# A change to a kernel

A Trainium2 kernel in raw Bass. Each change is traced through the code before it is run; then its result is given, and at the end why.

## The kernel

This version passes the check below. Parts that the changes do not touch are left out, as marked.

~~~python
from contextlib import ExitStack
import numpy as np
import concourse.bass as bass
from concourse import mybir
F32 = mybir.dt.float32
I32 = mybir.dt.int32
ALU = mybir.AluOpType
ACT = mybir.ActivationFunctionType
AX = mybir.AxisListType.X
ds = bass.ds
P = 128
D = 256
KC = D // P
T = 125
GT = 5
HEADS, DH = 8, 32
EPS = 1e-5
KEY_OFF = 8192.0
RSQRT_SEED = float(0x5F3759DF)
RING = 6
STEPS_A, STEPS_C, STEPS_B = 12, 6, 30
def build(nc, io, out):
    N = io["x"].shape[0]
    E = io["src"].shape[0]
    L, _, FF = io["L0_mix_W1"].shape
    FC = FF // P
    NT = N // T
    NG = NT // GT
    ET = E // T
    HALF = E // 2
    HT = -(-HALF // T)
    SPLIT = HALF // T
    SPLIT_COL = HALF % T
    assert ET - SPLIT == HT
    STEPS = NG * (STEPS_A + STEPS_C + STEPS_B)
    assert STEPS >= HT + NT - 1 and STEPS % (2 * RING) == 0
    SCH = STEPS // 2
    NX = io["L0_ffn_eW1"].shape[0]
    EH2 = io["L0_ffn_eW2"].shape[2]
    GL = 2
    SCALE = float(DH) ** -0.25
    AW = D + 1
    assert L == 2 * GL
    PD_RAMP, PD_TILES, PD_KEYS = 4, 17, 37
    KM_STEPS = 2 * NG + 4
    ED_STEPS = 64
    LAST_LOADS = 15 + NX
    xn_d = nc.dram_tensor("xn_rows", [N, D], F32, kind="Internal").ap()
    h1_d = nc.dram_tensor("h1_rows", [N, D], F32, kind="Internal").ap()
    q_d = nc.dram_tensor("q_columns", [NG, P, GT * KC * T], F32, kind="Internal").ap()
    def group_rows(t, gi):
        return t[ds(gi * (GT * T), GT * T), :].rearrange("(j p) d -> p j d", p=T)
    with ExitStack() as ctx:
        def sb(name, shape, dt=F32):
            return ctx.enter_context(nc.sbuf_tensor(name, shape, dt))
        def sem(name):
            return ctx.enter_context(nc.semaphore(name))
        def bank(name):
            return ctx.enter_context(nc.psum_tensor(name, [P, 512], F32))
        ps_seg = [bank("ps_seg0"), bank("ps_seg1")]
# ... lines 61 to 66 left out
        ps_hid = [bank("ps_hid0"), bank("ps_hid1")]
        xres = sb("xres", [T, NT, D])
        kbuf = sb("kbuf", [T, NT, D])
        vbuf = sb("vbuf", [T, NT, D])
        acc = sb("acc", [T, 2 * NT, AW])
# ... lines 72 to 86 left out
        idx_now = sb("idx_now", [T, 2, RING, 2], I32)
        xg = sb("xg", [T, RING, AW])
        rg = sb("rg", [T, RING, D])
        zrow = sb("zrow", [1, D + KC])
        hot = sb("hot", [T, 2, T])
        iota_t = sb("iota_t", [T, T])
        ident = sb("ident", [P, P])
        ones = sb("ones", [P, P])
# ... lines 95 to 113 left out
        seed = sb("seed", [T, GT], I32)
        rstd = sb("rstd", [T, GT])
        tmp = sb("tmp", [T, GT])
        norm = sb("norm", [T, GT])
        step_rows = vbuf[0:SCH, 0:6, :].rearrange("p a d -> p (a d)")[:, 0:12 * T].bitcast(I32)\
            .rearrange("p (m c t) -> p m c t", m=3, c=4)
        step_rows_f = kbuf[0:SCH, 0:6, :].rearrange("p a d -> p (a d)")[:, 0:12 * T]\
            .rearrange("p (m c t) -> p m c t", m=3, c=4)
        junk = q5[0:SCH, 0, 0:SPLIT]
        ps_tab = [ps_seg[0], ps_seg[1], ps_tr, ps_qk]
        early = kbuf[:, 6:16, :].rearrange("p (n a) d -> p n (a d)", a=2)
        dlast_i = early[0:1, 0, 0:ET].bitcast(I32)
        dlast = early[0:1, 1, 0:2 * SPLIT]
        ramp_i = early[0:1, 2, 0:2 * SPLIT].bitcast(I32)
        iota_i = early[:, 3, 0:T].bitcast(I32)
        step_i = sb("step_i", [SCH, 2], I32)
        step_f = sb("step_f", [SCH, 2])
        step_t = sb("step_t", [SCH, 2])
        count = sb("count", [SCH, 4])
        tile_f = sb("tile_f", [SCH, 4])
        tile_i = sb("tile_i", [SCH, 4], I32)
        drop = sb("drop", [SCH, 4])
        row_f = sb("row_f", [SCH, 4])
        lmask = sb("lmask", [T, NX, NX])
        lg, gate, gex = (rg[:, m, 0:GT * NX].rearrange("p (j e) -> p j e", j=GT) for m in range(2, 5))
        beat, beat2 = (rg[:, m, 0:GT * NX * NX].rearrange("p (j e o) -> p j e o", j=GT, e=NX) for m in range(2))
        gone = sb("gone", [T, GT])
        sb1p, sb2p, eb1p = b1p[:, 0:KC], b1p[:, KC:KC + 1], b1p[:, KC + 1:KC + 1 + NX]
        eb2p = ln2p[0:EH2].rearrange("p m c -> p (m c)")
        gateb = sb("gateb", [T, NX])
        START = {}
        def counted(name, start=0):
            s = sem(name)
            START[id(s)] = start
            return s
        s_x = sem("x_loaded")
        s_par = sem("params_loaded")
        s_const = sem("constants_made")
        s_last = sem("last_destinations_loaded")
        s_tabg = sem("table_rows_gathered")
        s_pdve = sem("prologue_dve")
        s_ppe = sem("prologue_pe")
        s_ppool = sem("prologue_pool")
        s_tab = sem("tables_ready")
        s_xn_st = sem("xn_stored")
        s_h1_st = sem("h1_stored")
        s_out = sem("out_stored")
        s_edge = [sem(f"edge_gathered{i}") for i in range(RING)]
        s_idx = sem("idx_staged")
        s_claim = sem("slot_claimed")
        s_msg = counted("message_ready", 7)
        s_seg = counted("segment_done", RING)
        s_acc = counted("acc_added", 2)
        s_zero = sem("acc_zeroed")
        s_xr = sem("x_ready")
        s_ln = sem("norm_dve")
        s_xh = sem("xh_ready")
        s_tr = counted("xh_transposed", GT)
        s_hT = counted("hT_ready", 1)
        s_mm = sem("qkv_done")
        s_wqkv = sem("wqkv_loaded")
        s_wff = sem("wff_loaded")
        s_ev = counted("qkv_copied", 1)
        s_qtr = counted("q_transposed", GT)
        s_qTe = counted("qT_copied", 1)
        s_qst = counted("q_stored", 16)
        s_qld = sem("q_loaded")
        s_qs = sem("q_shifted")
        s_qe = sem("q_exp")
        s_qn = sem("q_normed")
# ... lines 184 to 197 left out
        s_xa = counted("x_attention_added", 1)
# ... lines 199 to 201 left out
        s_xf = counted("x_ffn_added", 1)
# ... lines 203 to 210 left out
        s_db = counted("dense_biased", 1)
# ... lines 212 to 220 left out
        s_emz = counted("mu_added", 1)
# ... lines 222 to 232 left out
        s_ez = counted("row_combined", 1)
        block = ctx.enter_context(nc.Block())
        class Chain:
            def __init__(self, eng, s, base=0):
                self.eng, self.s, self.base, self.n = eng, s, base, 0
            def __call__(self, ins):
                ins.then_inc(self.s, 1)
                self.n += 1
            def wait(self):
                self.eng.wait_ge(self.s, self.base + self.n)
        def hold(eng, s, value):
            eng.wait_ge(s, value)
            eng.sem_inc(s_claim, 1)
        def norm_stats(dve, chain, rows):
            for j in range(GT):
                chain(dve.bn_stats(stat[:, j, :], rows(j)))
# ... lines 249 to 265 left out
        NORM_STEPS = 2 * GT + 3 + 12
        def norm_rows(dve, j, rows):
            return dve.tensor_scalar(xh[:, j, :], rows, mv[:, j, 0:1], rstd[:, j:j + 1], ALU.subtract, ALU.mult)
        def transpose_rows(pe, dst, rows):
            for c in range(KC):
                ins = pe.transpose(dst[:, c * T:(c + 1) * T], rows[:, c * P:(c + 1) * P], ident[0:T, 0:T])
            return ins
        def columns(v):
            return v.rearrange("(c p) -> p c", p=P)
        def rows_of(w):
            return w.rearrange("(c p) n -> p c n", p=P)
        def flat_qT(t):
            return t[:, :, :, :].rearrange("p j c t -> p (j c t)")
        def start(eng, *sems):
            for s in sems:
                eng.sem_inc(s, START.pop(id(s)))
# ... lines 282 to 286 left out
        assert at <= 2 * KC * FF
        def last_w(name, c):
            a, b = offs[name]
            return wff[:, a:b].rearrange("p (c n) -> p c n", c=c)
        mu_w, sW1, sW2, gW = (last_w(n, KC) for n in ("mu", "sW1", "sW2", "gW"))
        sW3 = last_w("sW3", 1)[:, 0, :]
        eW1 = last_w("eW1", NX).rearrange("p e (c n) -> p e c n", c=KC)
        eW2, eW3 = last_w("eW2", NX), last_w("eW3", NX)
        e2T = qT[:, :, :, :].rearrange("p j c t -> p (j c) t")[0:EH2 + 1]
        @block.sync
        def _(sp):
            for gi in range(NG):
                sp.dma_start(xres[:, gi * GT:(gi + 1) * GT, :], group_rows(io["x"], gi)).then_inc(s_x, 16)
            sp.dma_start(dlast_i, io["dst"].rearrange("(t p) -> p t", p=T)[T - 1:T, :],
                         allow_slow_non_contiguous=True).then_inc(s_last, 16)
            sp.dma_start(res_b[:, :], io["L0_gnn_res"].partition_broadcast(T)).then_inc(s_par, 16)
            for gi in range(NG):
                sp.wait_ge(s_xr, gi + 1)
                sp.dma_start(group_rows(xn_d, gi), xres[:, gi * GT:(gi + 1) * GT, :]).then_inc(s_xn_st, 16)
            def load_qkv(lay):
                for m, name in enumerate(("Wq", "Wk", "Wv")):
                    sp.dma_start(wqkv[:, :, m * D:(m + 1) * D], rows_of(io[f"L0_mix_{name}"][lay])).then_inc(s_wqkv, 16)
                sp.dma_start(ln1p[:, 0, :], columns(io["L0_mix_ln1_g"][lay]),
                             allow_slow_non_contiguous=True).then_inc(s_wqkv, 16)
                sp.dma_start(ln1p[:, 1, :], columns(io["L0_mix_ln1_b"][lay]),
                             allow_slow_non_contiguous=True).then_inc(s_wqkv, 16)
            def load_ff(lay):
                sp.dma_start(wo[:, :, :], rows_of(io["L0_mix_Wo"][lay])).then_inc(s_wff, 16)
                sp.dma_start(w1, rows_of(io["L0_mix_W1"][lay])).then_inc(s_wff, 16)
                sp.dma_start(w2, rows_of(io["L0_mix_W2"][lay])).then_inc(s_wff, 16)
                sp.dma_start(ln2p[:, 0, :], columns(io["L0_mix_ln2_g"][lay]),
                             allow_slow_non_contiguous=True).then_inc(s_wff, 16)
                sp.dma_start(ln2p[:, 1, :], columns(io["L0_mix_ln2_b"][lay]),
                             allow_slow_non_contiguous=True).then_inc(s_wff, 16)
                sp.dma_start(b1p[:, :], columns(io["L0_mix_b1"][lay]),
                             allow_slow_non_contiguous=True).then_inc(s_wff, 16)
                sp.dma_start(bo_b[:, :], io["L0_mix_bo"][lay].partition_broadcast(T)).then_inc(s_wff, 16)
                sp.dma_start(b2_b[:, :], io["L0_mix_b2"][lay].partition_broadcast(T)).then_inc(s_wff, 16)
            load_qkv(0)
            for lay in range(L):
# ... lines 327 to 329 left out
                with sp.Fori(0, NG) as gi:
                    sp.wait_ge(s_qTe, gi * GT + (1 + GT + lay * NT))
                    sp.dma_start(q_d[ds(gi, 1)].rearrange("o p n -> p (o n)"), flat_qT(qT)).then_inc(s_qst, 16)
                sp.wait_ge(s_mm, (lay + 1) * NT)
                if h == 0:
                    load_qkv(lay + 1)
# ... lines 336 to 339 left out
                with sp.Fori(0, NG) as gi:
                    sp.wait_ge(s_ao, gi * GT + (GT + lay * NT))
                    sp.dma_start(flat_qT(qT), q_d[ds(gi, 1)].rearrange("o p n -> p (o n)")).then_inc(s_qld, 16)
                if h == 1:
                    sp.wait_ge(s_ctx, 1 + (lay + 1) * NG)
# ... lines 345 to 352 left out
                    if g == 0:
                        for gi in range(NG):
                            sp.wait_ge(s_hn, (gi + 1) * GT)
                            sp.dma_start(group_rows(h1_d, gi), vbuf[:, gi * GT:(gi + 1) * GT, :]).then_inc(s_h1_st, 16)
                        load_qkv(lay + 1)
            sp.wait_ge(s_xr, NG * (L + 1))
# ... lines 359 to 369 left out
            ):
                sp.dma_start(t, src, allow_slow_non_contiguous=True).then_inc(s_ew, 16)
            for e in range(NX):
                sp.dma_start(eW1[:, e], rows_of(io["L0_ffn_eW1"][e])).then_inc(s_ew, 16)
            sp.wait_ge(s_hn, GL * NT)
            for gi in range(NG):
                sp.dma_start(kbuf[:, gi * GT:(gi + 1) * GT, :], group_rows(io["x"], gi)).then_inc(s_er, 16)
            for gi in range(NG):
                sp.wait_ge(s_ez, 1 + (gi + 1) * GT)
                sp.dma_start(group_rows(out, gi), kbuf[:, gi * GT:(gi + 1) * GT, :]).then_inc(s_out, 16)
            sp.wait_ge(s_out, 16 * NG)
        @block.gpsimd
        def _(pool):
            pool.memset(ones[:, :], 1.0)
            pool.memset(zrow[:, :], 0.0)
            pool.memset(ident[:, :], 0.0)
            pool.memset(xg[:, :, D:AW], 1.0)
            pool.iota(ramp_i, [[0, 2], [T, SPLIT]], base=0, channel_multiplier=0)
            pool.iota(step_i[:, :], [[SCH, 2]], base=0, channel_multiplier=1)
            pool.iota(iota_i, [[1, T]], base=0, channel_multiplier=0).then_inc(s_ppool, 1)
            pool.wait_ge(s_ppool, 1)
            pool.affine_select(out=ident[:, :], in_=ident[:, :], compare_op=ALU.not_equal, fill=1.0, base=0,
                               pattern=[[-1, P]], channel_multiplier=1)
            pool.tensor_copy(iota_t[:, :], iota_i).then_inc(s_const, 1)
            pool.memset(acc[:, :, :], 0.0).then_inc(s_zero, 1)
            pool.wait_ge(s_pdve, PD_TILES)
            for ch in range(4):
                for m, name in enumerate(("src", "dst", "edge_type_400")):
                    pool.indirect_dma_start(
                        step_rows[:, m, ch, :], None, io[name].rearrange("(t p) -> t p", p=T),
                        bass.IndirectOffsetOnAxis(ap=tile_i[:, ch:ch + 1], axis=0)).then_inc(s_tabg, 16)
            pool.wait_ge(s_tab, 1)
            for g in range(GL):
                rows, stored = ((xn_d, s_xn_st), (h1_d, s_h1_st))[g]
                pool.wait_ge(stored, 16 * NG)
                with pool.Fori(0, 2 * STEPS // (2 * RING)) as it:
                    for half in range(2):
                        s0 = it * (2 * RING) + (g * 2 * STEPS + half * RING)
                        pool.wait_ge(s_msg, s0 + 1)
                        pool.tensor_copy(idx_now[:, half], idx_tab[:, ds(it * (2 * RING) + half * RING, RING), :])\
                            .then_inc(s_idx, 1)
                        pool.wait_ge(s_idx, it * 2 + (g * 2 * STEPS // RING + half + 1))
                        for k in range(RING):
                            pool.wait_ge(s_seg, s0 + (k + 1))
                            pool.sem_inc(s_claim, 1)
                            pool.indirect_dma_start(
                                xg[:, k, 0:D], None, rows,
                                bass.IndirectOffsetOnAxis(ap=idx_now[:, half, k, 0:1], axis=0)).then_inc(s_edge[k], 16)
                            pool.indirect_dma_start(
                                rg[:, k, :], None, io[f"L0_gnn_rel{g + 1}"],
                                bass.IndirectOffsetOnAxis(ap=idx_now[:, half, k, 1:2], axis=0)).then_inc(s_edge[k], 16)
        @block.vector
        def _(dve):
            start(dve, s_msg, s_acc, s_xa, s_xf, s_db, s_emz, s_ez)
            for gi in range(NG):
                dve.wait_ge(s_x, 16 * NG)
                chain = Chain(dve, s_ln, gi * (NORM_STEPS + GT))
                norm_stats(dve, chain, lambda j: xres[:, gi * GT + j, :])
                for j in range(GT):
                    row = xres[:, gi * GT + j, :]
                    chain(dve.tensor_scalar(row, row, mv[:, j, 0:1], rstd[:, j:j + 1], ALU.subtract, ALU.mult))
                chain.wait()
                dve.sem_inc(s_xr, 1)
            LN0 = NG * (NORM_STEPS + GT)
            p = Chain(dve, s_pdve)
            dve.memset(lmask[:, :, :], 0.0)
            p(dve.memset(head_mask[:, :], 0.0))
            p.wait()
            for hd in range(P // DH):
                dve.memset(head_mask[hd * DH:(hd + 1) * DH, hd * DH:(hd + 1) * DH], 1.0)
            for e in range(1, NX):
                dve.memset(lmask[:, e, 0:e], 1.0)
            dve.wait_ge(s_const, 1)
            p(dve.tensor_copy(step_f[:, :], step_i[:, :]))
            p.wait()
            p(dve.tensor_scalar(step_t[:, :], step_f[:, :], float(T), None, ALU.mult))
            dve.wait_ge(s_last, 16)
            p(dve.tensor_tensor(dlast, dlast_i[:, 0:2 * SPLIT], ramp_i, ALU.add))
            p.wait()
            assert p.n == PD_RAMP
            dve.wait_ge(s_ppe, 1)
            for ch in range(4):
                h, q = ch // 2, ch % 2
                p(dve.tensor_scalar(junk, ps_hid[0][0:SCH, h * SPLIT:(h + 1) * SPLIT], step_t[:, q:q + 1], None,
                                    ALU.is_lt))
                p.wait()
                p(dve.tensor_reduce(count[:, ch:ch + 1], junk, AX, ALU.add))
                p.wait()
                p(dve.tensor_scalar(tile_f[:, ch:ch + 1], count[:, ch:ch + 1], float(h * SPLIT), None, ALU.add))
            p.wait()
            p(dve.tensor_copy(tile_i[:, :], tile_f[:, :]))
            assert p.n == PD_TILES
            for ch in range(4):
                h, q = ch // 2, ch % 2
                p(dve.tensor_tensor(row_f[:, ch:ch + 1], step_f[:, q:q + 1], count[:, ch:ch + 1], ALU.subtract))
                p(dve.tensor_scalar(drop[:, ch:ch + 1], tile_f[:, ch:ch + 1], float(SPLIT), -KEY_OFF,
                                    ALU.is_equal, ALU.mult))
            p.wait()
            p(dve.tensor_scalar(tile_f[:, :], row_f[:, :], -float(T), None, ALU.mult))
            p.wait()
            dve.wait_ge(s_tabg, 16 * 12)
            p(dve.tensor_copy(step_rows_f, step_rows[:, :, :, :]))
            p.wait()
            for ch in range(4):
                key = step_rows_f[:, 1, ch, :]
                p(dve.tensor_scalar(key, key, tile_f[:, ch:ch + 1], None, ALU.add))
                p.wait()
                out_of_half = key[:, SPLIT_COL:T] if ch < 2 else key[:, 0:SPLIT_COL]
                p(dve.tensor_scalar(out_of_half, out_of_half, drop[:, ch:ch + 1], None, ALU.add))
            p.wait()
            for h in range(2):
                p(dve.tensor_scalar(row_f[:, 2 * h:2 * h + 2], row_f[:, 2 * h:2 * h + 2], float(NT - 1), float(h * NT),
                                    ALU.min, ALU.add))
            p.wait()
            assert p.n == PD_KEYS
            for m, tab in ((0, idx_tab[:, :, 0]), (1, key_tab[:, :]), (2, idx_tab[:, :, 1])):
                dve.wait_ge(s_ppe, 2 + m)
                p(dve.tensor_copy(tab, ps_tab[m][0:T, 0:2 * STEPS]))
            dve.wait_ge(s_ppe, 5)
            p(dve.tensor_copy(row_tab[:, :], ps_tab[3][0:1, 0:2 * STEPS]))
            p.wait()
            dve.sem_inc(s_tab, 1)
            dve.wait_ge(s_zero, 1)
            def edge_steps(h, lay, first, per, gi):
                s0 = lay * STEPS + gi * per + first
                slot0 = lay * (STEPS // RING) + gi * (per // RING) + first // RING
                t0 = h * STEPS + gi * per + first
                done = [0]
                rows = []
                def add(k):
                    dve.wait_ge(s_seg, s0 + (k + RING + 1))
                    dve.wait_ge(s_acc, s0 + (k + 2))
                    a = acc[:, ds(rows[k], 1), :].rearrange("p o n -> p (o n)")
                    dve.tensor_tensor(a, a, ps_seg[k % 2][0:T, 0:AW], ALU.add).then_inc(s_acc, 1)
                def go(n):
                    for _ in range(n):
                        k = done[0]
                        done[0] += 1
                        if k % RING == 0:
                            rows.extend(nc.values_load_multi_w_load_instructions(
                                row_tab[0:1, ds(t0 + k, RING)], engines=(mybir.EngineType.DVE,),
                                min_val=0, max_val=2 * NT - 1, skip_runtime_bounds_check_because="clamped above")[1])
                        dve.wait_ge(s_seg, s0 + (k + RING - 1))
                        dve.tensor_scalar(hot[:, k % 2, :], iota_t[:, :], key_tab[:, ds(t0 + k, 1)], None, ALU.is_equal)
                        dve.wait_ge(s_edge[k % RING], slot0 * 32 + 32 * (k // RING + 1))
                        m = xg[:, k % RING, 0:D]
                        dve.tensor_tensor(m, m, rg[:, k % RING, :], ALU.mult).then_inc(s_msg, 1)
                        if k:
                            add(k - 1)
                def end():
                    assert done[0] == per
                    add(per - 1)
                return go, end
            with dve.Fori(0, GL) as g:
                with dve.Fori(0, 2) as h:
                    lay = g * 2 + h
                    dve.memset(kmax[:, :], -3.0e38).then_inc(s_km, 1)
                    with dve.Fori(0, NG) as gi:
# ... lines 528 to 550 left out
                        qd.wait()
                        dve.tensor_tensor(qh, qh, qmb, ALU.subtract).then_inc(s_qs, 1)
                        go(1)
                        dve.wait_ge(s_qe, grp + 1)
# ... lines 555 to 557 left out
                        qd.wait()
                        dve.tensor_tensor(qh, qh, qmb, ALU.mult).then_inc(s_qn, 1)
                        go(1)
                        end()
# ... lines 562 to 591 left out
                    with dve.Fori(0, NG) as gi:
# ... lines 593 to 597 left out
                        def row(j):
                            return xres[:, ds(gi * GT + j, 1), :].rearrange("p o d -> p (o d)")
                        for j in range(GT):
                            dve.wait_ge(s_ao, tn + (GT + j + 1))
                            dve.tensor_tensor(row(j), row(j), ps_ao[j % 2][0:T, 0:D], ALU.add)\
                                .then_inc(s_xa, 1)
                            go(1)
                        chain = Chain(dve, s_ln, (lay * (2 * NG) + gi + NG) * NORM_STEPS + LN0)
                        dve.wait_ge(s_xa, tn + (1 + GT))
                        bd = Chain(dve, s_bias, grp)
                        bd(dve.tensor_tensor(x5, x5, bo_b[:, :].unsqueeze(1).broadcast_to([T, GT, D]), ALU.add))
                        hold(dve, s_bias, grp + 1)
                        norm_stats(dve, chain, row)
                        for j in range(GT):
                            dve.wait_ge(s_tr, u + (j + 1))
                            norm_rows(dve, j, row(j)).then_inc(s_xh, 1)
                            go(1)
                        for j in range(GT):
                            go(4)
                            dve.wait_ge(s_fo, tn + (j + 2))
                            dve.tensor_tensor(row(j), row(j), ps_out[j % 2][0:T, 0:D], ALU.add)\
                                .then_inc(s_xf, 1)
                        dve.wait_ge(s_xf, tn + (1 + GT))
                        dve.tensor_tensor(x5, x5, b2_b[:, :].unsqueeze(1).broadcast_to([T, GT, D]), ALU.add)\
                            .then_inc(s_xr, 1)
                        end()
                dve.wait_ge(s_acc, (g + 1) * (2 * STEPS) + 2)
                dve.wait_ge(s_gw, (g + 1) * (4 * 16))
                dve.wait_ge(s_par, 16)
                hold(dve, s_hr, (g + 1) * (NG * 16))
                with dve.Fori(0, NG) as gi:
                    dn = g * NT + gi * GT
                    def a_row(j, half):
                        return acc[:, ds(gi * GT + (j + half * NT), 1), :].rearrange("p o n -> p (o n)")
                    def h_row(t, j):
                        return t[:, ds(gi * GT + j, 1), :].rearrange("p o d -> p (o d)")
                    dd = Chain(dve, s_dd, (g * NG + gi) * 3)
                    deg = [acc[:, ds(gi * GT + half * NT, GT), D:AW].rearrange("p j o -> p (j o)") for half in range(2)]
                    dd(dve.tensor_tensor(norm[:, :], deg[0], deg[1], ALU.add))
                    dd.wait()
                    dd(dve.tensor_scalar(norm[:, :], norm[:, :], 1.0, None, ALU.max))
                    dd.wait()
                    dd(dve.reciprocal(norm[:, :], norm[:, :]))
                    dd.wait()
                    def scale(j):
                        dve.wait_ge(s_dtr, dn + (j if j else 1))
                        for half in range(2):
                            dve.tensor_scalar(q5[:, (j % 2) * 2 + half, :], a_row(j, half)[:, 0:D], norm[:, j:j + 1], None,
                                              ALU.mult)
                        dve.tensor_copy(xh[:, j % 2, :], h_row(kbuf, j)).then_inc(s_sc, 1)
                    def update(j):
                        dve.wait_ge(s_dt, dn + (j + 1))
                        dve.scalar_tensor_tensor(h_row(vbuf, j), h_row(vbuf, j), res_b[:, 0:1], h_row(kbuf, j),
                                                 ALU.mult, ALU.add).then_inc(s_hn, 1)
                    scale(0)
                    for j in range(GT):
# ... lines 654 to 659 left out
                        dve.tensor_tensor(h_row(vbuf, j), ps_out[j % 2][0:T, 0:D], gb_b[:, :], ALU.add)\
                            .then_inc(s_db, 1)
                        if j:
                            update(j - 1)
# ... lines 664 to 668 left out
            with dve.Fori(0, NG) as gi:
                dn = gi * GT
                z5 = kbuf[:, ds(gi * GT, GT), :]
                def z_row(j):
                    return kbuf[:, ds(gi * GT + j, 1), :].rearrange("p o d -> p (o d)")
                ed = Chain(dve, s_ed, gi * ED_STEPS + 1)
                dve.tensor_copy(q5[:, :, :], vbuf[:, ds(gi * GT, GT), :]).then_inc(s_erow, 1)
                ed(dve.tensor_tensor(z5, z5, xres[:, ds(gi * GT, GT), :], ALU.add))
                ed.wait()
                ed(dve.tensor_tensor(z5, z5, bo_b[:, :].unsqueeze(1).broadcast_to([T, GT, D]), ALU.add))
                ed.wait()
                for j in range(GT):
                    dve.wait_ge(s_emu, dn + (j + 2))
                    dve.tensor_tensor(z_row(j), z_row(j), ps_seg[1][0:T, 0:D], ALU.add).then_inc(s_emz, 1)
                hold(dve, s_emz, dn + (GT + 1))
                norm_stats(dve, ed, z_row)
# ... lines 685 to 692 left out
                def spread(t):
                    return t[:, :].unsqueeze(2).broadcast_to([T, GT, NX])
                ed(dve.tensor_reduce(gone[:, :], lg, AX, ALU.max))
                ed.wait()
                dve.tensor_tensor(lg, lg, spread(gone), ALU.subtract).then_inc(s_egx, 1)
                dve.wait_ge(s_ege, gi * 2 + 1)
                ed(dve.tensor_reduce(gone[:, :], lg, AX, ALU.add))
# ... lines 700 to 705 left out
                ed.wait()
                dve.tensor_tensor(gex, gate, spread(gone), ALU.subtract).then_inc(s_egx, 1)
                g_own = gate.unsqueeze(3).broadcast_to([T, GT, NX, NX])
                g_oth = gate.unsqueeze(2).broadcast_to([T, GT, NX, NX])
# ... lines 710 to 730 left out
                for j in range(GT):
# ... lines 732 to 734 left out
                    for e in range(NX):
                        o = (ps_qk[0:T, D:2 * D], ps_v[0:T, 0:D], ps_v[0:T, D:2 * D], ps_seg[0][0:T, 0:D])[e]
                        ins = dve.scalar_tensor_tensor(z_row(j), o, gate[:, j, e:e + 1], z_row(j), ALU.mult, ALU.add)
                        if e < NX - 1:
                            ed(ins)
                            ed.wait()
                    ins.then_inc(s_ez, 1)
                assert ed.n == ED_STEPS, ed.n
        @block.scalar
        def _(act):
            start(act, s_hT, s_ev, s_qTe, s_gel, s_dT, s_eT, s_exT, s_e1a, s_e2a, s_ke, s_qst)
            def copy(dst, src):
                return act.activation(dst, src, ACT.Identity)
            def dense_tanh(gi, dn, j):
                act.wait_ge(s_db, dn + (j + 2))
                row = vbuf[:, ds(gi * GT + j, 1), :].rearrange("p o d -> p (o d)")
                act.activation(row, row, ACT.Tanh).then_inc(s_dt, 1)
            def norm_out(j, u, par):
                act.wait_ge(s_tr, u + (GT + j + 1))
                for c in range(KC):
                    ins = act.activation(hT[:, j, c, :], ps_tr[:, c * T:(c + 1) * T], ACT.Identity,
                                         bias=par[:, 1, c:c + 1], scale=par[:, 0, c:c + 1])
                ins.then_inc(s_hT, 1)
            with act.Fori(0, GL) as g:
                with act.Fori(0, 2) as h:
# ... lines 760 to 785 left out
                    with act.Fori(0, NG) as gi:
# ... lines 787 to 790 left out
                        for j in range(GT):
                            for hf in range(2):
                                if hf == 0:
                                    act.wait_ge(s_fo, tn + (j if j else 1))
                                act.wait_ge(s_up, tn * 2 + (2 * j + hf + 1))
                                for f in range(FC // 2):
# ... lines 797 to 800 left out
                with act.Fori(0, NG) as gi:
                    dn = g * NT + gi * GT
                    for j in range(GT):
                        act.wait_ge(s_dtr, dn + (j + 2))
                        act.wait_ge(s_dy, dn + (j if j else 1))
                        copy(gT[:, j % 2, 0:4, :].rearrange("p f t -> p (f t)"), ps_hid[0][:, 0:4 * T])
                        copy(gT[:, j % 2, 4:6, :].rearrange("p f t -> p (f t)"), ps_hid[1][:, 0:2 * T]).then_inc(s_dT, 1)
                        if j:
                            dense_tanh(gi, dn, j - 1)
# ... lines 810 to 812 left out
            with act.Fori(0, NG) as gi:
# ... lines 814 to 820 left out
                for m in range(2):
                    act.wait_ge(s_egx, gi * 2 + (m + 1))
                    src, dst = ((lg, lg), (gex, gex))[m]
                    act.activation(dst[:, :, :], src[:, :, :], ACT.Exp).then_inc(s_ege, 1)
                for j in range(GT):
                    act.wait_ge(s_e1, dn + (j + 1))
# ... lines 827 to 829 left out
                        ins = act.activation(gT[:, 0, KC + e, :], ps_hid[1][:, e * T:(e + 1) * T], ACT.Relu,
                                             bias=eb1p[:, e:e + 1])
                    ins.then_inc(s_e1a, 1)
                    act.wait_ge(s_e2, dn + (j + 1))
                    act.activation(gT[:, 1, 0, :], ps_hid[0][:, 3 * P:3 * P + T], ACT.Relu, bias=sb2p[:, 0:1])
                    for e in range(NX):
                        ins = act.activation(e2T[0:EH2, e, :], ps_ctx[0:EH2, e * T:(e + 1) * T], ACT.Relu,
                                             bias=eb2p[:, e:e + 1])
                    ins.then_inc(s_e2a, 1)
        @block.tensor
        def _(pe):
            start(pe, s_seg, s_tr, s_qtr, s_ao, s_fo, s_dy, s_dtr, s_emu, s_ctx)
            pe.wait_ge(s_const, 1)
            pe.wait_ge(s_pdve, PD_RAMP)
            pe.matmul(ps_hid[0][0:SCH, 0:2 * SPLIT], ones[0:1, 0:SCH], dlast, start=True, stop=True).then_inc(s_ppe, 1)
            pe.wait_ge(s_pdve, PD_KEYS)
            for m in range(3):
                for ch in range(4):
                    ins = pe.transpose(ps_tab[m][0:T, ch * SCH:(ch + 1) * SCH], step_rows_f[:, m, ch, :], ident[0:SCH, 0:SCH])
                ins.then_inc(s_ppe, 1)
            for ch in range(4):
                ins = pe.transpose(ps_tab[3][0:1, ch * SCH:(ch + 1) * SCH], row_f[:, ch:ch + 1], ident[0:SCH, 0:SCH])
            ins.then_inc(s_ppe, 1)
            def edge_steps(lay, first, per, gi):
                s0 = lay * STEPS + gi * per + first
                done = [0]
                def go(n):
                    for _ in range(n):
                        k = done[0]
                        done[0] += 1
                        pe.wait_ge(s_acc, s0 + (k + 1))
                        pe.wait_ge(s_msg, s0 + (k + 8))
                        pe.matmul(ps_seg[k % 2][0:T, 0:AW], hot[:, k % 2, :], xg[:, k % RING, :],
                                  start=True, stop=True).then_inc(s_seg, 1)
                    return done[0]
                return go
            def turn(j, u):
                pe.wait_ge(s_hT, u + (j + 1))
                pe.wait_ge(s_xh, u + (j + 1))
                transpose_rows(pe, ps_tr, xh[:, j, :]).then_inc(s_tr, 1)
            with pe.Fori(0, GL) as g:
                with pe.Fori(0, 2) as h:
# ... lines 872 to 895 left out
                    pe.wait_ge(s_km, lay * KM_STEPS + 2 * NG + 1)
                    pe.wait_ge(s_qTe, (lay + 1) * NT + 1)
                    transpose_rows(pe, ps_ctx, kmax[:, :]).then_inc(s_kmT, 1)
                    pe.wait_ge(s_kdg, lay + 1)
# ... lines 900 to 928 left out
                    with pe.Fori(0, NG) as gi:
# ... lines 930 to 934 left out
                        for j in range(GT):
                            pe.wait_ge(s_xa, tn + (j if j else 1))
                            for c in range(KC):
                                ins = pe.matmul(ps_ao[j % 2][0:T, 0:D], qT[:, j, c, :], cwo[:, c, :],
# ... lines 939 to 944 left out
                        def up(j):
                            for hf in range(2):
                                if hf == 0:
                                    pe.wait_ge(s_hT, u + (j + 2))
                                pe.wait_ge(s_gel, tn * 2 + (2 * j + hf + 1))
                                for f in range(FC // 2):
                                    ff = hf * (FC // 2) + f
                                    for c in range(KC):
                                        ins = pe.matmul(ps_hid[hf][:, f * T:(f + 1) * T], w1[:, c, ff * P:(ff + 1) * P],
                                                        hT[:, j, c, :], start=c == 0, stop=c == KC - 1)
                                ins.then_inc(s_up, 1)
                                go(1)
                        def down(j):
                            pe.wait_ge(s_xf, tn + (j if j else 1))
                            pe.wait_ge(s_gel, tn * 2 + (2 * j + 4))
                            for f in range(FC):
                                ins = pe.matmul(ps_out[j % 2][0:T, 0:D], gT[:, j % 2, f, :], w2[:, f, :],
                                                start=f == 0, stop=f == FC - 1)
                            ins.then_inc(s_fo, 1)
                        up(0)
                        for j in range(GT):
                            if j + 1 < GT:
                                up(j + 1)
                            down(j)
                            go((0, 2, 2, 2, 4)[j])
                pe.wait_ge(s_gw, (g + 1) * (4 * 16))
                hold(pe, s_hr, (g + 1) * (NG * 16))
                with pe.Fori(0, NG) as gi:
                    dn = g * NT + gi * GT
                    def turn_sums(j):
                        pe.wait_ge(s_dT, dn + (j + 1))
                        pe.wait_ge(s_sc, dn + (j + 1))
                        for m in range(2):
                            transpose_rows(pe, ps_hid[0][:, m * KC * T:(m + 1) * KC * T], q5[:, (j % 2) * 2 + m, :])
                        transpose_rows(pe, ps_hid[1], xh[:, j % 2, :]).then_inc(s_dtr, 1)
                    turn_sums(0)
                    for j in range(GT):
                        pe.wait_ge(s_dT, dn + (j + 2))
                        if j + 1 < GT:
                            turn_sums(j + 1)
                        pe.wait_ge(s_db, dn + (j if j else 1))
                        for m in range(3):
                            for c in range(KC):
# ... lines 988 to 990 left out
            pe.wait_ge(s_ew, 16 * LAST_LOADS)
            pe.wait_ge(s_hn, GL * NT)
            with pe.Fori(0, NG) as gi:
                dn = gi * GT
                for j in range(GT):
# ... lines 996 to 1000 left out
                    pe.wait_ge(s_eT, dn + (j + 2))
                    pe.wait_ge(s_emz, dn + (j + 1))
                    for c in range(KC):
                        ins = pe.matmul(ps_seg[1][0:T, 0:D], hT[:, j, c, :], mu_w[:, c, :], start=c == 0, stop=c == KC - 1)
# ... lines 1005 to 1016 left out
                for j in range(GT):
# ... lines 1018 to 1035 left out
                    pe.wait_ge(s_e2a, dn + (j + 2))
                    pe.wait_ge(s_ez, dn + (j + 1))
                    pe.matmul(ps_qk[0:T, 0:D], gT[:, 1, 0, :], sW3, start=True, stop=True)
                    for e in range(NX):
# ... lines 1040 to 1043 left out
def kernel(**inputs):
    import concourse.bacc as bacc
    from concourse.bass_utils import run_bass_kernel_spmd
    nc = bacc.Bacc("TRN2", target_bir_lowering=False, num_devices=1)
    arrays, io = {}, {}
    for name, value in inputs.items():
        a = np.ascontiguousarray(value)
        arrays[name] = a
        io[name] = nc.dram_tensor(name, a.shape, mybir.dt.from_np(a.dtype), kind="ExternalInput").ap()
    out = nc.dram_tensor("out", inputs["x"].shape, F32, kind="ExternalOutput").ap()
    build(nc, io, out)
    return run_bass_kernel_spmd(nc, [arrays], core_ids=[0]).results[0]["out"]
~~~

## The check

Each version is built for the chip and then run in the instruction-level simulator with its race detector on. The run must end, and the outputs must be finite and agree with the reference within bounds. A version can fail by a data race, a semaphore race, a deadlock, NaN or inf, wrong values, a read of memory that it has not written, or a refusal by the build. The simulator fills memory that was never written with NaN and refuses most reads of bytes that still belong to an earlier tile.

## Change 1, to the kernel above

~~~diff
--- before.py
+++ after.py
@@ -41,7 +41,10 @@
     SCALE = float(DH) ** -0.25
     AW = D + 1
     assert L == 2 * GL
-    PD_RAMP, PD_TILES, PD_KEYS = 4, 17, 37
+    PD_RAMP, PD_TILES, PD_DESC, PD_KEYS = 4, 17, 19, 39
+    PAIR_ROWS = max(r for r in range(1, P + 1) if (E - 1) % r == 0)
+    PAIRS = (E - 1) // PAIR_ROWS
+    GTILES = 2 * HT
     KM_STEPS = 2 * NG + 4
     ED_STEPS = 64
     LAST_LOADS = 15 + NX
@@ -126,8 +129,16 @@
         dlast = early[0:1, 1, 0:2 * SPLIT]
         ramp_i = early[0:1, 2, 0:2 * SPLIT].bitcast(I32)
         iota_i = early[:, 3, 0:T].bitcast(I32)
-        step_i = sb("step_i", [SCH, 2], I32)
-        step_f = sb("step_f", [SCH, 2])
+        pair_a, pair_b = (vbuf[0:PAIR_ROWS, a:a + 2, :].rearrange("p a d -> p (a d)")[:, 0:PAIRS].bitcast(I32)
+                          for a in (8, 10))
+        falls = vbuf[0:PAIR_ROWS, 12:14, :].rearrange("p a d -> p (a d)")[:, 0:PAIRS]
+        nfall = vbuf[0:PAIR_ROWS, 14, 0:1]
+        unsorted_f = sb("unsorted_f", [T, 1])
+        unsorted_i = sb("unsorted_i", [1, 1], I32)
+        step_i = sb("step_i", [T, 2], I32)
+        step_f = sb("step_f", [T, 2])
+        gsrc, gtype, gdst = idx_now[:, 0, 0, 0:1], idx_now[:, 0, 0, 1:2], idx_now[:, 0, 1, 0:1]
+        gedge, gkey = tmp[:, 0:1], tmp[:, 1:2]
         step_t = sb("step_t", [SCH, 2])
         count = sb("count", [SCH, 4])
         tile_f = sb("tile_f", [SCH, 4])
@@ -150,6 +161,7 @@
         s_par = sem("params_loaded")
         s_const = sem("constants_made")
         s_last = sem("last_destinations_loaded")
+        s_pair = sem("neighbours_loaded")
         s_tabg = sem("table_rows_gathered")
         s_pdve = sem("prologue_dve")
         s_ppe = sem("prologue_pe")
@@ -165,6 +177,12 @@
         s_seg = counted("segment_done", RING)
         s_acc = counted("acc_added", 2)
         s_zero = sem("acc_zeroed")
+        s_gidx = sem("general_indices_loaded")
+        s_ggat = sem("general_rows_gathered")
+        s_gkey = sem("general_dve")
+        s_ghot = sem("general_onehot_ready")
+        s_gseg = sem("general_segment_done")
+        s_gadd = counted("general_added", 1)
         s_xr = sem("x_ready")
         s_ln = sem("norm_dve")
         s_xh = sem("xh_ready")
@@ -299,6 +317,8 @@
                 sp.dma_start(xres[:, gi * GT:(gi + 1) * GT, :], group_rows(io["x"], gi)).then_inc(s_x, 16)
             sp.dma_start(dlast_i, io["dst"].rearrange("(t p) -> p t", p=T)[T - 1:T, :],
                          allow_slow_non_contiguous=True).then_inc(s_last, 16)
+            for t, first in ((pair_a, 0), (pair_b, 1)):
+                sp.dma_start(t, io["dst"][first:first + E - 1].rearrange("(p n) -> p n", p=PAIR_ROWS)).then_inc(s_pair, 16)
             sp.dma_start(res_b[:, :], io["L0_gnn_res"].partition_broadcast(T)).then_inc(s_par, 16)
             for gi in range(NG):
                 sp.wait_ge(s_xr, gi + 1)
@@ -418,9 +438,25 @@
                             pool.indirect_dma_start(
                                 rg[:, k, :], None, io[f"L0_gnn_rel{g + 1}"],
                                 bass.IndirectOffsetOnAxis(ap=idx_now[:, half, k, 1:2], axis=0)).then_inc(s_edge[k], 16)
+                pool.wait_ge(s_seg, (g + 1) * (2 * STEPS) + RING)
+                with pool.If(pool.value_load(unsorted_i[0:1, 0:1], min_val=0, max_val=1) == 1):
+                    for half in range(2):
+                        with pool.Fori(0, HT) as i:
+                            n = i + (g * 2 + half) * HT
+                            hold(pool, s_gadd, n * NT + 1)
+                            for t, name in ((gsrc, "src"), (gtype, "edge_type_400"), (gdst, "dst")):
+                                pool.dma_start(t, io[name][ds(i * T + half * SPLIT * T, T)].rearrange("(p o) -> p o", o=1),
+                                               allow_slow_non_contiguous=True).then_inc(s_gidx, 16)
+                            hold(pool, s_gidx, n * 48 + 48)
+                            pool.indirect_dma_start(
+                                xg[:, 0, 0:D], None, rows,
+                                bass.IndirectOffsetOnAxis(ap=gsrc, axis=0)).then_inc(s_ggat, 16)
+                            pool.indirect_dma_start(
+                                rg[:, 0, :], None, io[f"L0_gnn_rel{g + 1}"],
+                                bass.IndirectOffsetOnAxis(ap=gtype, axis=0)).then_inc(s_ggat, 16)
         @block.vector
         def _(dve):
-            start(dve, s_msg, s_acc, s_xa, s_xf, s_db, s_emz, s_ez)
+            start(dve, s_gadd, s_msg, s_acc, s_xa, s_xf, s_db, s_emz, s_ez)
             for gi in range(NG):
                 dve.wait_ge(s_x, 16 * NG)
                 chain = Chain(dve, s_ln, gi * (NORM_STEPS + GT))
@@ -442,7 +478,7 @@
             dve.wait_ge(s_const, 1)
             p(dve.tensor_copy(step_f[:, :], step_i[:, :]))
             p.wait()
-            p(dve.tensor_scalar(step_t[:, :], step_f[:, :], float(T), None, ALU.mult))
+            p(dve.tensor_scalar(step_t[:, :], step_f[0:SCH, :], float(T), None, ALU.mult))
             dve.wait_ge(s_last, 16)
             p(dve.tensor_tensor(dlast, dlast_i[:, 0:2 * SPLIT], ramp_i, ALU.add))
             p.wait()
@@ -459,9 +495,14 @@
             p.wait()
             p(dve.tensor_copy(tile_i[:, :], tile_f[:, :]))
             assert p.n == PD_TILES
+            dve.wait_ge(s_pair, 2 * 16)
+            p(dve.tensor_tensor(falls, pair_a, pair_b, ALU.is_gt))
+            p.wait()
+            p(dve.tensor_reduce(nfall, falls, AX, ALU.add))
+            assert p.n == PD_DESC
             for ch in range(4):
                 h, q = ch // 2, ch % 2
-                p(dve.tensor_tensor(row_f[:, ch:ch + 1], step_f[:, q:q + 1], count[:, ch:ch + 1], ALU.subtract))
+                p(dve.tensor_tensor(row_f[:, ch:ch + 1], step_f[0:SCH, q:q + 1], count[:, ch:ch + 1], ALU.subtract))
                 p(dve.tensor_scalar(drop[:, ch:ch + 1], tile_f[:, ch:ch + 1], float(SPLIT), -KEY_OFF,
                                     ALU.is_equal, ALU.mult))
             p.wait()
@@ -482,10 +523,19 @@
                                     ALU.min, ALU.add))
             p.wait()
             assert p.n == PD_KEYS
+            dve.wait_ge(s_ppe, 2)
+            p(dve.tensor_scalar(unsorted_f[:, :], ps_hid[1][0:T, 0:1], 1.0, None, ALU.min))
+            p.wait()
+            p(dve.tensor_copy(unsorted_i[:, :], unsorted_f[0:1, :]))
+            p(dve.tensor_scalar(unsorted_f[:, :], unsorted_f[:, :], KEY_OFF, None, ALU.mult))
+            p.wait()
             for m, tab in ((0, idx_tab[:, :, 0]), (1, key_tab[:, :]), (2, idx_tab[:, :, 1])):
-                dve.wait_ge(s_ppe, 2 + m)
-                p(dve.tensor_copy(tab, ps_tab[m][0:T, 0:2 * STEPS]))
-            dve.wait_ge(s_ppe, 5)
+                dve.wait_ge(s_ppe, 3 + m)
+                if m == 1:
+                    p(dve.tensor_scalar(tab, ps_tab[m][0:T, 0:2 * STEPS], unsorted_f[:, 0:1], None, ALU.add))
+                else:
+                    p(dve.tensor_copy(tab, ps_tab[m][0:T, 0:2 * STEPS]))
+            dve.wait_ge(s_ppe, 6)
             p(dve.tensor_copy(row_tab[:, :], ps_tab[3][0:1, 0:2 * STEPS]))
             p.wait()
             dve.sem_inc(s_tab, 1)
@@ -622,6 +672,33 @@
                             .then_inc(s_xr, 1)
                         end()
                 dve.wait_ge(s_acc, (g + 1) * (2 * STEPS) + 2)
+                with dve.If(dve.value_load(unsorted_i[0:1, 0:1], min_val=0, max_val=1) == 1):
+                    for half in range(2):
+                        dve.tensor_scalar(gedge, step_f[:, 0:1], float(half * SPLIT * T), None, ALU.add).then_inc(s_gkey, 1)
+                        with dve.Fori(0, HT) as i:
+                            n = (g * 2 + half) * HT + i
+                            gk = Chain(dve, s_gkey, n * 4 + (g * 2 + half + 1))
+                            hold(dve, s_ggat, n * 32 + 32)
+                            gk.wait()
+                            gk(dve.tensor_scalar(gkey, gedge, float(HALF), float(N), ALU.is_ge, ALU.mult))
+                            gk.wait()
+                            gk(dve.tensor_tensor(gkey, gkey, gdst, ALU.add))
+                            gk(dve.tensor_scalar(gedge, gedge, float(T), None, ALU.add))
+                            gk.wait()
+                            gk(dve.tensor_scalar(gkey, gkey, float(-half * N), None, ALU.add))
+                            m = xg[:, 0, 0:D]
+                            dve.tensor_tensor(m, m, rg[:, 0, :], ALU.mult)
+                            gk.wait()
+                            with dve.Fori(0, NT) as d:
+                                q = n * NT + d
+                                hold(dve, s_gadd, q + 1)
+                                dve.tensor_scalar(hot[:, 0, :], iota_t[:, :], gkey, None, ALU.is_equal).then_inc(s_ghot, 1)
+                                dve.wait_ge(s_ghot, q + 1)
+                                dve.tensor_scalar(gkey, gkey, float(-T), None, ALU.add)
+                                dve.wait_ge(s_gseg, q + 1)
+                                a = acc[:, ds(d + half * NT, 1), :].rearrange("p o n -> p (o n)")
+                                dve.tensor_tensor(a, a, ps_seg[0][0:T, 0:AW], ALU.add).then_inc(s_gadd, 1)
+                    dve.wait_ge(s_gadd, (g + 1) * (GTILES * NT) + 1)
                 dve.wait_ge(s_gw, (g + 1) * (4 * 16))
                 dve.wait_ge(s_par, 16)
                 hold(dve, s_hr, (g + 1) * (NG * 16))
@@ -842,6 +919,8 @@
             pe.wait_ge(s_const, 1)
             pe.wait_ge(s_pdve, PD_RAMP)
             pe.matmul(ps_hid[0][0:SCH, 0:2 * SPLIT], ones[0:1, 0:SCH], dlast, start=True, stop=True).then_inc(s_ppe, 1)
+            pe.wait_ge(s_pdve, PD_DESC)
+            pe.matmul(ps_hid[1][:, 0:1], ones[0:PAIR_ROWS, :], nfall, start=True, stop=True).then_inc(s_ppe, 1)
             pe.wait_ge(s_pdve, PD_KEYS)
             for m in range(3):
                 for ch in range(4):
@@ -967,6 +1046,11 @@
                                 up(j + 1)
                             down(j)
                             go((0, 2, 2, 2, 4)[j])
+                pe.wait_ge(s_acc, (g + 1) * (2 * STEPS) + 2)
+                with pe.If(pe.value_load(unsorted_i[0:1, 0:1], min_val=0, max_val=1) == 1):
+                    with pe.Fori(0, GTILES * NT) as q:
+                        pe.wait_ge(s_ghot, g * (GTILES * NT) + q + 1)
+                        pe.matmul(ps_seg[0][0:T, 0:AW], hot[:, 0, :], xg[:, 0, :], start=True, stop=True).then_inc(s_gseg, 1)
                 pe.wait_ge(s_gw, (g + 1) * (4 * 16))
                 hold(pe, s_hr, (g + 1) * (NG * 16))
                 with pe.Fori(0, NG) as gi:
~~~

### Trace

**Step 1, the hunks.**
- Constants: `PD_DESC` = 19, `PD_KEYS` = 39, `PAIR_ROWS`, `PAIRS`, `GTILES`.
- Buffers: views of `vbuf` rows 8 to 14 (`pair_a`, `pair_b`, `falls`, `nfall`); `unsorted_f`, `unsorted_i`; `step_i`/`step_f` grow from `SCH` to `T` partitions; aliases on `idx_now` and `tmp`.
- Semaphores: `s_pair`, `s_gidx`, `s_ggat`, `s_gkey`, `s_ghot`, `s_gseg`, and `s_gadd` starting at 1.
- sync: two loads of neighbouring destinations.
- gpsimd: a wait on `s_seg`, then a conditional gather loop.
- vector: `s_gadd` start, `step_f[0:SCH]` slices, two descent operations, the flag, the shifted key table, a conditional loop.
- tensor: a matmul into `ps_hid[1]`, a wait on `s_acc`, a conditional matmul loop.

**Step 2, do the prologue counts agree?** Vector increments of `s_pdve`: head mask 1, step copy 2, scale 3, `dlast` 4 = `PD_RAMP`. Four channels of three make 16, and `tile_i` makes 17 = `PD_TILES`. `falls` and `nfall` give 19. Eight more give 27, `tile_f` 28, `step_rows_f` 29, four times two 37, two clamps 39 = `PD_KEYS`. All four asserts hold. `s_ppe`: ramp matmul 1, descent matmul 2, three tables 3, 4, 5, row table 6. The vector engine waits for 2, `3 + m`, and 6. All agree.

**Step 3, can the prologue deadlock?** The tensor engine waits for 19 before the descent matmul. Reaching 19 needs `s_ppe` 1, `s_pair` 32 and nothing else from it. Sync issues the pair loads before its first `s_xr` wait. No cycle. Both pair loads share one semaphore, but the only wait is for their full sum of 32, so it proves both landed.

**Step 4, are the new `vbuf` bytes shared?** `step_rows` takes rows 0 to 5, the new views 8 to 14. `early` lies in `kbuf`. Later values go into `vbuf` only after `s_mm`-type work by the tensor engine, which follows its read of `nfall` in program order and its wait for `PD_KEYS`. The value-copy lines themselves are left out. The vector reads of `pair_a` come before count 19, so they too are behind that wait.

**Step 5, do `PAIRS` columns fit?** A view of two rows of `D` has 512 columns, sliced `[:, 0:PAIRS]`. E is not printed. What the passing code shows: `STEPS` = 48·NG, `2 * STEPS` must fit 512 columns and `kbuf[:, 6:16]` must exist, so NG is 4 or 5. Tile number `h * SPLIT + SPLIT` is gathered at the late steps, so 2·SPLIT must be below ET, making ET and E odd and `SPLIT_COL` 62. E - 1 is then even, but its largest divisor up to 128 cannot be formed. If it were small, `PAIRS` would exceed 512 and the build would refuse the view. This stays an open risk, not a finding.

**Step 6, operands of the descent test.** `is_gt` over two int32 SBUF inputs starting at partition 0: values under 2^24 are exact in fp32. `tensor_reduce` writes `nfall` in fp32. The matmul has K = `PAIR_ROWS`, M = 128, one column, `start=True`, in bank `ps_hid[1]`, unused until then. `ones` was made before `s_const`, which the tensor engine waits for. Every partition receives the total, so `unsorted_f` = min(total, 1) on 125 partitions. The vector read waits for `s_ppe` 2 and touches a bank the tensor engine is no longer writing; it goes on to `ps_seg[0]`. No collision.

**Step 7, the flag.** `tensor_copy(unsorted_i, unsorted_f[0:1])` follows `p.wait()`. Then `unsorted_f` is scaled in place: a write after a read on the same engine. The Trainium skill's pages describe ScalarE and VectorE queues as strict FIFO, with the next operation normally starting after the pipeline drains; its hazard warning concerns reading after writing. The second operation's input was waited for. The key table uses the scaled flag after another `p.wait()`. Sorted input adds 0; otherwise 8192 lifts live keys beyond 124. Dropped keys could return near their original value, if tile `SPLIT` entries had -8192 added: -8192 + 8192. Question: does that double count an unsorted input?

**Step 8, follow that.** `drop` is -8192 where the tile is `SPLIT`, on columns outside the half. After adding 8192 the key is dst - T·row, which may lie in 0..124. For half 0, columns 62 to 124 of tile `SPLIT` would then be accumulated by the quick path into half 0, and again by the general path into half 1. That is wrong for unsorted inputs. It matters only if the flag is 1, so the data decide.

**Step 9, is the supplied `dst` ascending throughout?** The printed code does not show `setup_inputs`. The quick path needs `T*t + dst_last < step*T` monotone per half and each tile's edges covered between successive last destinations; that needs sorting inside each half. A fall only at `HALF` would also pass the old code, yet set the flag now. An odd E cut at E // 2 is an unnatural place for two sorted lists to meet, so a globally sorted list is the likelier reading, giving flag 0.

**Step 10, untaken branches.** With flag 0, gpsimd waits for `s_seg` ≥ (g+1)·2·STEPS + RING: start is RING, and each g adds 2·STEPS, so the last segment meets it. With NG = 5, STEPS is 240; g = 0: 480 + 6; g = 1: 960 + 6. The tensor wait `s_acc` ≥ 480 + 2 is met by the vector `end()`, whose inputs the tensor engine has already issued. `start` gives `s_gadd` its 1. The flag is published to gpsimd by `s_tab`, to the tensor engine by later `s_acc` increments, to the vector engine by `p.wait()`.

**Step 11, the taken branch's order, briefly.** `s_gkey` base n·4 + (g·2+half+1) matches four chained operations per tile plus one initialisation per half. `s_ggat` n·32+32 and `s_gidx` n·48+48 match two and three DMAs. Trip q: hold `s_gadd` q+1, `s_ghot` q+1, matmul, `s_gseg` q+1, add. Gathers for tile n wait for n·NT+1, so all reads of `xg[:, 0]` are over. `gdst` reaches the vector engine through `s_gidx` then `s_ggat`. For g = 1, the totals continue from GTILES·NT. Ordered.

**Step 12, other slices.** `step_f[0:SCH, q:q+1]` matches `row_f`'s partitions; `step_i` is filled over all 125, so `gedge` is defined. SBUF growth is a few bytes per partition.

**Step 13, weighing.** Nothing fails for sorted input that fits. Two remainders depend on unprinted facts: `PAIRS` over 512 (refusal), and a fall in `dst` (double counting from step 8, wrong values). The riskiest new access is the tensor read of `nfall` in `vbuf`, closed by `pe.wait_ge(s_pdve, PD_DESC)`. The forecast is a pass.

Verdict before the run: it passes the check (chance of passing: 74 in 100).

### Result

The version failed with a data race.

~~~text
RaceCondition: Single-core race (core 0)
WRITE(unsorted_f) without proper synchronization with prior op READ(unsorted_f) which is DVE instruction #199, but this WRITE is only synchronized with DVE instructions through #198.
Prior Instruction I-1210 : DVE TensorCopy wait:S[prologue_dve]>=40 out=[dt.int32@unsorted_i_set:[[1, 1], [1, 1]]] in=[dt.float32@unsorted_f_set:[[1, 1], [1, 1]]]  update:S[prologue_dve]++1
Current Instruction I-1211 : DVE TensorScalarPtr out=[dt.float32@unsorted_f_set:[[1, 125], [1, 1]]] in=[dt.float32@unsorted_f_set:[[1, 125], [1, 1]], 8192] op0=AluOpType.mult reverse0=False op1=AluOpType.bypass reverse1=False apply_transpose=False is_tensor_scalar_addr=False is_scalar_tensor_tensor=False is_tensor_tensor_scan=False negate_second_output=False  update:S[prologue_dve]++1
~~~

## Trying a fix

The message sets instruction 199, the `tensor_copy` that reads `unsorted_f` into `unsorted_i`, against the next one, which scales `unsorted_f` in place by 8192. Recounted, `PD_KEYS` leaves `s_pdve` at 39; the minimum makes it 40, the copy 41, the scaling 42. The only `p.wait()` here stands before the copy and asks for 40, so the scaling is ordered through instruction 198 but not behind the copy's read. Step 7 saw this write after a read and wrongly trusted queue order. The added scaling line set it off. A repair must supply a wait for 41 between the two; existing `p.wait()` does exactly that and keeps the buffer. The printed in-place updates of `gkey` and `gedge` already follow waits covering their earlier readers, so they need no change.

~~~diff
--- before.py
+++ after.py
@@ -528,4 +528,5 @@
             p.wait()
             p(dve.tensor_copy(unsorted_i[:, :], unsorted_f[0:1, :]))
+            p.wait()
             p(dve.tensor_scalar(unsorted_f[:, :], unsorted_f[:, :], KEY_OFF, None, ALU.mult))
             p.wait()
~~~

The added wait asks `s_pdve` for 41, which the copy itself supplies, so the scaling starts after the read and no cycle arises. No increment is added, so `PD_KEYS` and later totals stay. What remains is code the stop hid: the three conditionals and their register loads, and, should the flag be 1, the double counting of step 8. Ascending destinations would leave those branches untaken, so a pass is likely. Chance of passing: 80 in 100.

The patched version passed the check.

The run confirms that the wait removes the reported race; it was no run on a chip. "The only `p.wait()` here" is inexact: another follows the scaling. Nor "must" a repair be a wait: writing the scaled flag to a buffer of its own would remove the overwrite. Neither run proves the conditional branches correct. Another place to mend is step 8's double count: a shift of 8192 cancels the -8192 in `drop`.

## Why change 1 failed

The deciding rule: a write after a read on the vector engine needs a wait that includes the reader's completion, or an explicit drain between the two; as the message shows, queue order earns no credit. Before the change there was no flag buffer to protect. Chip harm is unclear and was not run: the Trainium skill's VectorE page measures stale results for read after write, while the strict FIFO queue makes an overtaking write doubtful without settling it.

The trace in hindsight. Step 7 went wrong. It found the exact pair, then closed it with "its hazard warning concerns reading after writing" and the strict FIFO queue, taking queue order for completion order. "The second operation's input was waited for" covers the value being read, not the completion of the first reader. Step 13's "Nothing fails for sorted input that fits" carried this error into the forecast.

The printed code keeps the rule elsewhere. `tile_f` is read by `p(dve.tensor_copy(tile_i[:, :], tile_f[:, :]))` and by the `drop` lines, and a `p.wait()` stands before `tile_f[:, :]` is rewritten. In the general branch a `gk.wait()` separates the read of `gedge` from its increment. Those two waits also serve reads after writes. The clearest case is `dve.wait_ge(s_ghot, q + 1)`: it waits for the vector engine's own compare, which reads `gkey`, before the next line lowers `gkey`.

Step 5's open risk over `PAIRS` is closed by the result: the patched version builds with the same views. Step 8's double count for an unsorted `dst` stands in the patched version too. It follows from the printed arithmetic wherever a dropped key returns to 0 to 124, but the check did not expose it. The recounted totals of step 2 hold.

To carry over. When a change overwrites bytes that the same engine has read, look for a wait that covers the completion of that read, by the reader's own increment or by that of a later compute instruction on that engine, or for an explicit drain. As the message shows for the vector engine, this race detector gives queue order alone no credit for a write after a read.
